# A change to a kernel

A Trainium2 kernel in raw Bass. Each change is traced through the code before it is run; then its result is given, and at the end why.

## The inputs

From the reference program:

~~~python
kernel_name = 'mk_adaln_ffn_d1_seqx_r4_bf0c65'
~~~

The reference program's inputs, by name, type and shape:

~~~text
x: float32 [32, 64, 1024]
cond_128: float32 [32, 128]
fside_S_0: float32 [64]
L0_cond_weight: float32 [64, 16, 9]
L0_cond_c_weight: float32 [64, 128]
L0_ffn_A_w: float32 [512, 1024]
L0_ffn_B_w: float32 [1024, 512]
L0_ffn_Wq_w: float32 [16, 1024]
L0_ffn_keys: float32 [64, 16]
~~~

## The kernel

This version passes the check below. Parts that the changes do not touch are left out, as marked.

~~~python
from contextlib import ExitStack
import concourse.bass as bass
from concourse import mybir
ALU = mybir.AluOpType
ACT = mybir.ActivationFunctionType
F32 = mybir.dt.float32
F32R = mybir.dt.float32r
P = 128
TAKEN = -float(2**127)
SCALING = 2.0
# ... lines 11 to 16 stand in the diff
NH = NN // 2
CI = 16
R = 8
LB = 128
NM = LB + 1
LK = LB // 2
L = 1024
J = 512
RD = 16
JQ = J + RD
HB = JQ // 2
E = 64
RANK = 8
JC = J // P
D = 128
SMALL_CW, SMALL_C, SMALL_B, SMALL_K, SMALL_KH, SMALL_M = 0, 64, 96, 100, 164, 228
SMALL = 229
def adaln_ffn(nc, x_blocks, x_rows, conv_w, a_wq, b_w, small, out):
    with ExitStack() as ctx:
        def sb(name, shape, dt=F32):
            return ctx.enter_context(nc.sbuf_tensor(name, shape, dt))
        def ps(name, shape):
            return ctx.enter_context(nc.psum_tensor(name, shape, F32))
        def sem(name):
            return ctx.enter_context(nc.semaphore(name))
# ... lines 42 to 58 stand in the diff
        h_t = sb("h_t", [P, R, P])
        h_hi = sb("h_hi", [P, 2, R, P], F32R)
        h_lo = sb("h_lo", [P, 2, R, P], F32R)
        a_raw = sb("a_raw", [P, R, JQ])
        a_hi = sb("a_hi", [P, R, JQ], F32R)
        a_lo = sb("a_lo", [P, R, JQ], F32R)
# ... lines 65 to 75 stand in the diff
        q_hi = sb("q_hi", [P, 2 * RD], F32R)
        q_c = sb("q_c", [P, 2 * RD], F32R)
        q_f = sb("q_f", [P, P])
# ... lines 79 to 88 left out
        e_top = sb("e_top", [P, E])
# ... lines 90 to 95 stand in the diff
        p_z = ps("p_z", [P, 2, 512])
        p_out = ps("p_out", [P, 2, 512])
        p_t = ps("p_t", [P, 512])
        s_ones = sem("s_ones")
        s_iz = sem("s_iz")
        s_ident = sem("s_ident")
        s_w = [sem(f"s_w{g}") for g in range(NG)]
# ... lines 103 to 109 stand in the diff
        s_keys = sem("s_keys")
        s_st = [sem(f"s_st{k}") for k in range(XN)]
        s_whi = sem("s_whi")
        s_wlo = sem("s_wlo")
        s_wlop = sem("s_wlop")
        s_blop = sem("s_blop")
        s_xhi = sem("s_xhi")
        s_xlo = sem("s_xlo")
        s_xd = sem("s_xd")
        s_ws = sem("s_ws")
        s_wshi = sem("s_wshi")
        s_wslo = sem("s_wslo")
        s_cs = sem("s_cs")
        s_cu = sem("s_cu")
        s_conv = sem("s_conv")
        s_hc = sem("s_hc")
        s_tr = sem("s_tr")
# ... lines 127 to 129 left out
        s_alo = sem("s_alo")
# ... lines 131 to 148 left out
        s_qtp = sem("s_qtp")
        s_qt = sem("s_qt")
# ... lines 151 to 155 left out
        s_zg = sem("s_zg")
        s_zt = sem("s_zt")
        s_zo = sem("s_zo")
        s_zi = sem("s_zi")
        s_zthi = sem("s_zthi")
        s_ztlo = sem("s_ztlo")
        s_out = sem("s_out")
        s_added = sem("s_added")
        block = ctx.enter_context(nc.Block())
# ... lines 165 to 172 left out
        def x_split_count(t, half=1):
            return 2 * t + half + 1 if t < 2 else t + 3
        BP = 4
# ... lines 176 to 178 left out
            return (s_blo, c) if c else (s_blop, BP)
# ... lines 180 to 186 stand in the diff
            if t == 1:
# ... lines 188 to 194 stand in the diff
            return (s_hc, t + 2) if t < TW else (s_conv, 2 * t + ab + 1)
        def conv_rows(t, half=1):
            if t == 0 and half:
                return p_conv[:, 2, :].rearrange("q (ab kn) -> q ab kn", ab=2)
            return p_out[:] if t == 1 else p_conv[:, 0:2, 0:256] if t == 0 else p_conv[:, 0:2, :]
        def z_bank(t, k):
            return (p_out if t == 1 else p_z)[:, k, :]
        def u_bank(pair):
            return p_z[:, 0, :] if pair else p_t[:]
        def scores_at(t):
            return z_bank(t, 0)[:, HB:HB + (2 if t >= TS else 1) * E]
        def parts(t):
            if t == NT - 1:
                return ((p_out[:, 0, :], 0, 512), (p_out[:, 1, 0:256], 512, 768), (p_z[:, 0, 0:256], 768, 1024))
            return ((p_out[:, 0, :], 0, 512), (p_out[:, 1, :], 512, 1024))
# ... lines 210 to 219 stand in the diff
                else:
                    sp.wait_ge(*b_lo_done(t))
# ... lines 222 to 234 stand in the diff
            load_blocks(3)
            sp.dma_start(sm[:, SMALL_KH:SMALL], small[:, SMALL_KH:SMALL]).then_inc(s_keys, 16)
            sp.dma_start(w_raw[:, 1], conv_w[:, 1]).then_inc(s_w[1], 16)
# ... lines 238 to 245 stand in the diff
                    sp.wait_ge(s_zi, 16 * (t - 1))
                for tb in range(4):
                    sp.dma_start(z_dram[t % 2, :, :, tb, :].rearrange("q jl x -> jl q x"),
# ... lines 249 to 261 stand in the diff
            z_in(1)
            load_rows(1)
            load_rows(2)
            load_rows(3)
            z_out(2)
# ... lines 267 to 293 stand in the diff
            pool.wait_ge(s_iz, 1)
            nc.gpsimd.affine_select(out=ident[:], in_=ident[:], compare_op=ALU.not_equal, fill=1.0, base=0,
# ... lines 296 to 313 left out
        def _(act):
            def high(dst, src, s):
                nc.scalar.activation(dst, src, ACT.Copy).then_inc(s, 1)
            def split_w(g):
# ... lines 318 to 324 stand in the diff
                else:
                    act.wait_ge(*x_come(t))
                if t >= 2:
                    act.wait_ge(s_conv, 2 * (t - 1))
                if t >= TW:
                    act.wait_ge(s_xd, 2 * (t - TW + 1))
                high(x_part(x_hi[:, t % 2], t, half), x_raw(t, half), s_xhi)
            def sum_w(g):
# ... lines 333 to 339 stand in the diff
                    act.wait_ge(s_u, 1)
                if t >= 2:
                    act.wait_ge(s_tr, 2 * (t - 1))
                samples = NH if t == 0 else NN
                for n in range(samples):
                    sample = n + NH * half if t == 0 else n
                    at = t % TG * NN + sample
# ... lines 347 to 367 left out
            def split_a(r):
                act.wait_ge(s_a[r], 16)
                high(a_hi[:, r, :], a_raw[:, r, :], s_ahi)
            def split_b(c):
# ... lines 372 to 382 stand in the diff
                    act.wait_ge(s_qz, 1)
                if 1 <= i < TS:
                    act.wait_ge(s_qtp, i)
                if i > TS:
                    act.wait_ge(s_qd, i - TS)
                query = z_bank(i, 1)[:, J - HB:HB]
                if i < TS:
                    high(q_w[:, 0:RD], query, s_q)
                else:
                    high(q_s[:].rearrange("t (k d) -> t k d", k=2), query.unsqueeze(1).to_broadcast([P, 2, RD]), s_q)
            def copy_q(i):
                act.wait_ge(s_qtp, i + 1)
                high(q_f[:], p_t[:, 0:P], s_qt)
            def split_q(i):
                act.wait_ge(s_qd, i - TS + 1)
                high(q_hi[:], q_x[:], s_qhi)
            def spread_q(i):
                act.wait_ge(s_qlo, i - TS + 1)
# ... lines 401 to 403 left out
                for b in range(4):
                    block = slice(32 * b, 32 * b + 32)
# ... lines 406 to 453 left out
            take_q(3)
# ... lines 455 to 461 stand in the diff
                else:
                    split_q(i)
                    spread_q(i)
# ... lines 465 to 480 stand in the diff
            def direct(t, half, ab, k, first, last):
                w, x = ((w_hi, x_hi), (w_hi, x_lo), (w_lo, x_hi))[k]
                blocks = x[:, t % 2, half * XG:(half + 1) * XG] if t == 0 else x[:, t % 2, 0:XS]
                samples = NH if t == 0 else NN
                even, odd = blocks[:, 0:samples * (LK + 1)], blocks[:, samples * (LK + 1):]
                for s, part in enumerate((odd, even[:, samples:]) if ab else (even[:, 0:samples * LK], odd)):
                    mm = nc.tensor.matmul(conv_rows(t, half)[:, ab, :], w[:, t // TG % 2, s, :], part,
# ... lines 488 to 532 left out
            def conv_products(t, dst, ws, part, onto):
                for k, (w, x) in enumerate(((ws[0], x_hi), (ws[1], x_hi), (ws[0], x_lo))):
                    if x is x_lo:
                        pe.wait_ge(*x_lo_done(t))
                    mm = nc.tensor.matmul(dst, w, x[:, t % 2, part * XO:(part + 1) * XO], start=k == 0 and not onto,
                                          stop=k == 2, skip_group_check=onto)
                return mm
            def conv_sum(t):
                g = t // TG
                if t == TW or t % TG == 0:
                    pe.wait_ge(s_wshi, g)
                    pe.wait_ge(s_wslo, g)
                    pe.wait_ge(s_whi, g + 1)
                    pe.wait_ge(*w_lo_done(g))
                pe.wait_ge(s_xhi, x_split_count(t))
                if t == TW:
# ... lines 549 to 561 stand in the diff
                if chunks[0] == 0:
                    if k == 0 and 1 in banks:
# ... lines 564 to 567 left out
                            pe.wait_ge(*rows_done(1))
# ... lines 569 to 575 stand in the diff
                for r in chunks:
                    if t == 0 and k == 0:
                        pe.wait_ge(*a_hi_done(r))
                    if t == 0 and k == 2:
                        pe.wait_ge(s_alo, r + 1)
                    for b in banks:
                        mm = nc.tensor.matmul(z_bank(t, b)[:, 0:HB], h[:, t % 2, r, :], a[:, r, b * HB:(b + 1) * HB],
                                              start=k == 0 and r == 0, stop=k == 2 and r == R - 1)
                        if k == 2 and r == R - 1:
                            mm.then_inc(s_zq if b else s_z, 1)
            def turn_q(i):
                pe.wait_ge(s_q, i + 1)
                if i == 0:
                    pe.wait_ge(s_ident, 1)
                    pe.wait_ge(s_u, 1)
                if i >= 1:
                    pe.wait_ge(s_qt, i)
                nc.tensor.transpose(p_t[:, 0:P], q_w[:], ident[:]).then_inc(s_qtp, 1)
            def scores(i):
                if i < TS:
                    pe.wait_ge(s_qt, i + 1)
                else:
                    pe.wait_ge(s_qsp, i - TS + 1)
# ... lines 599 to 602 left out
            def out_high(t, k):
# ... lines 604 to 633 stand in the diff
            conv(1)
# ... lines 635 to 656 left out
            out_high(0, 1)
# ... lines 658 to 684 stand in the diff
            out_part(NT - 1, 2)
        @block.vector
        def _(dve):
            def low(dst, src, hi, s):
# ... lines 689 to 709 stand in the diff
                dve.wait_ge(*rows_done(t, part))
# ... lines 711 to 713 left out
                if t == 0:
                    half = slice(part * NH, (part + 1) * NH)
# ... lines 716 to 729 left out
            def round_a(r):
                dve.wait_ge(s_a[r], 16)
                nc.vector.tensor_copy(a_hi[:, r, :], a_raw[:, r, :]).then_inc(s_ahd, 1)
            def split_b(c):
                dve.wait_ge(s_bhi, c + 1)
# ... lines 735 to 742 stand in the diff
            def turn_q(i):
# ... lines 744 to 794 left out
            def turn_z(i):
                dve.wait_ge(s_zg, 2 * (i + 1))
                if i >= 1:
                    dve.wait_ge(s_zo, 64 * i)
                nc.vector.transpose(z_t.rearrange("p (q c tl) -> p c q tl", q=4, c=JC),
# ... lines 800 to 810 stand in the diff
                nc.vector.tensor_tensor(u[:, gs], u_bank(pair)[:, 0:2 * P].rearrange("c (g n) -> c g n", n=P)[:, :, 0:32],
                                        sm[:, SMALL_B + 2 * pair:SMALL_B + 2 * pair + 2].unsqueeze(2).to_broadcast([P, 2, 32]),
                                        ALU.add).then_inc(s_u, 1)
# ... lines 814 to 879 left out
            turn_h(4, 0)
# ... lines 881 to 889 stand in the diff
                top_first(i)
# ... lines 891 to 920 stand in the diff
                    split_h(i + 2)
                if TS <= i + 1 < NT:
# ... lines 923 to 931 stand in the diff
            add(NT - 1, 2)
def laid_out(x, cond, bias, conv_w, cond_w, A_w, B_w, Wq_w, keys):
# ... lines 934 to 936 left out
    blocks = padded.reshape(32 // NN, NN, NG, CI, NM, R).transpose(2, 0, 3, 5, 1, 4).reshape(NT, P, NN, NM)
# ... lines 938 to 941 left out
    x_blocks = np.concatenate([halves, by_kind(blocks[1:])], axis=0)
# ... lines 943 to 961 left out
    for row in range(0, P, 2 * RD):
# ... lines 963 to 967 left out
def kernel(**inputs):
# ... lines 969 to 975 stand in the diff
        arrays[f"in_{name}"] = a
# ... lines 977 to 980 left out
    rows = r.results[0]["out_dram"].reshape(NG, 32 // NN, NN, CI, L)
    return np.ascontiguousarray(rows.transpose(1, 2, 0, 3, 4).reshape(32, 64, L))
~~~

## The check

Each version is built for the chip and then run in the instruction-level simulator with its race detector on. The run must end, and the outputs must be finite and agree with the reference within bounds. A version can fail by a data race, a semaphore race, a deadlock, NaN or inf, wrong values, a read of memory that it has not written, or a refusal by the build. The simulator fills memory that was never written with NaN and refuses most reads of bytes that still belong to an earlier tile. The race detector takes semaphore waits and drains, with what follows from them, as order. Queue order serves between TensorE's matmuls and transposes, except in the row-tile case below; on another engine it does not order a compute instruction's write after an earlier compute instruction's read, whatever the distance. It also counts as data races, when nothing orders them, two engines on one PSUM bank and 32-partition quadrant, reads included; two matmuls from different row tiles of one tiling mode into one bank and quadrant; and two Pool instructions in which different Q7 cores both read or both write the same 16 partitions, the cores being counted from each operand's start partition. A wait on an engine's compute instruction covers its earlier compute instructions. Most reads of SBUF or PSUM bytes last written under another tensor's name are refused, padding included.

## Change 1, to the kernel above

~~~diff
--- before.py
+++ after.py
@@ -11,6 +11,9 @@
 NT = 16
 TW = 5
 TS = 4
+FP = 6
+NP = 4
+LD = FP + 2 * NP
 NN = 8
 NG = 4
 TG = NT // NG
@@ -42,17 +45,17 @@
         XB, XN = 3, 4
         XE, XO = NN * (LK + 1), NN * LK
         XS, XG = XE + XO, NH * NM
+        XW = XS + XO
         ident = sb("ident", [P, P])
-        ones = sb("ones", [P, P])
-        x_blk = sb("x_blk", [P, XB, XS + 2 * XO])
+        x_blk = sb("x_blk", [P, XB * XS])
         x_hi = sb("x_hi", [P, 2, 3 * XO], F32R)
         x_lo = sb("x_lo", [P, 2, 3 * XO], F32R)
         x_nat = sb("x_nat", [P, XN, L])
         b_raw = x_nat
-        w_raw = sb("w_raw", [P, NG, 2, P])
+        w_raw = sb("w_raw", [P, 2, 2, P])
         w_hi = sb("w_hi", [P, 2, 2, P], F32R)
         w_lo = sb("w_lo", [P, 2, 2, P], F32R)
-        ws_raw = sb("ws_raw", [P, NG, P])
+        ws_raw = sb("ws_raw", [P, P])
         ws_hi = sb("ws_hi", [P, 2, P], F32R)
         ws_lo = sb("ws_lo", [P, 2, P], F32R)
         h_c = sb("h_c", [P, 2, NN, LB])
@@ -65,11 +68,13 @@
         b_hi = sb("b_hi", [P, JC, L], F32R)
         b_lo = sb("b_lo", [P, JC, L], F32R)
         sm = sb("sm", [P, SMALL])
-        cw = sb("cw", [P, NG, R, CI])
+        cw = h_t[:, 0:NG, :].rearrange("d g (r c) -> d g r c", c=CI)
+        ones = h_t[:, NG, :]
         u = sb("u", [P, NG, 32])
-        z_g = sb("z_g", [P, J])
-        zt_hi = sb("zt_hi", [P, 2, JC, P], F32R)
-        zt_lo = sb("zt_lo", [P, 2, JC, P], F32R)
+        zt_hi = sb("zt_hi", [P, 7, 2, P], F32R)
+        zt_lo = sb("zt_lo", [P, 7, 2, P], F32R)
+        bt_hi = sb("bt_hi", [P, 4, 2, J], F32R)
+        bt_lo = sb("bt_lo", [P, 4, 2, J], F32R)
         q_w = sb("q_w", [P, P])
         q_s = sb("q_s", [P, 2 * RD])
         q_x = sb("q_x", [P, 2 * RD])
@@ -90,6 +95,10 @@
         e_sum = sb("e_sum", [P, 1])
         e_inv = sb("e_inv", [P, 1])
         z_t = a_raw[:, 2, 0:J]
+        z_g = a_raw[:, 7, 0:J]
+        b_sums = (a_raw[:, 3:5, 0:J], a_raw[:, 5:7, 0:J], h_c[:, 0].rearrange("p (a n) k -> p a (n k)", a=2))
+        z_sums = h_c[:, 0].rearrange("p (s tb) x -> p s tb x", s=2)
+        w_late = h_c[:, 1, 0:4].rearrange("p (g s) q -> p g s q", g=2)
         zt_raw = [a_raw[:, b, 0:J].rearrange("p (tb c tl) -> p tb c tl", tb=4, c=JC) for b in range(2)]
         z_dram = nc.dram_tensor("z_dram", (2, 4, 32, 4, P), F32, kind="Internal").ap()
         p_conv = ps("p_conv", [P, 3, 512])
@@ -103,7 +112,36 @@
         s_x0 = [sem(f"s_x0{h}") for h in range(2)]
         s_x1 = [sem(f"s_x1{h}") for h in range(2)]
         s_xb = [sem(f"s_xb{k}") for k in range(XB)]
+        s_xe = [sem(f"s_xe{k}") for k in range(2)]
         s_xn = [sem(f"s_xn{k}") for k in range(XN)]
+        s_bt = [sem(f"s_bt{k}") for k in range(4)]
+        s_btsum = sem("s_btsum")
+        s_bthi = sem("s_bthi")
+        s_btlo = sem("s_btlo")
+        s_zsum = sem("s_zsum")
+        s_z1hi = sem("s_z1hi")
+        s_z1lo = sem("s_z1lo")
+        s_z12hi = sem("s_z12hi")
+        s_z12lo = sem("s_z12lo")
+        s_z34hi = sem("s_z34hi")
+        s_z34lo = sem("s_z34lo")
+        s_z22hi = sem("s_z22hi")
+        s_z22lo = sem("s_z22lo")
+        s_p1 = sem("s_p1")
+        s_p2 = sem("s_p2")
+        s_p3 = sem("s_p3")
+        s_p4 = sem("s_p4")
+        s_p5 = sem("s_p5")
+        s_p6 = sem("s_p6")
+        s_p7 = sem("s_p7")
+        s_xy = sem("s_xy")
+        s_yz = sem("s_yz")
+        s_zx = sem("s_zx")
+        s_vadd = sem("s_vadd")
+        s_c11 = sem("s_c11")
+        s_c12 = sem("s_c12")
+        s_c21 = sem("s_c21")
+        s_c22 = sem("s_c22")
         s_a = [sem(f"s_a{r}") for r in range(R)]
         s_b = [sem(f"s_b{c}") for c in range(JC)]
         s_small = sem("s_small")
@@ -180,7 +218,31 @@
         def x_lo_done(t, half=1):
             return s_xlo, x_split_count(t, half)
         def x_come(t):
+            if t >= TW:
+                return s_xe[t % 2], 16 * ((t - TW) // 2 + 1)
             return s_xb[t % XB], 16 * (t // XB + (t % XB == 2))
+        def x_slot(t):
+            return x_blk[:, t % 2 * XW:(t % 2 + 1) * XW] if t >= TW else x_blk[:, t % XB * XS:(t % XB + 1) * XS]
+        def w_src(g):
+            return w_raw[:, g] if g < 2 else w_late[:, g - 2]
+        def out_count(t, k):
+            return 2 * (t if t < FP else t - 2 * NP) + k + 1
+        def zt_first(t):
+            return 4 * (t % 2)
+        def zt_of(tile):
+            return zt_raw[tile % 2].rearrange("j tb c tl -> j c tb tl")
+        def zt_half(tile, half):
+            return a_raw[:, tile % 2, 0:J].rearrange("j (tb x) -> j tb x", tb=4)[:, :, 64 * half:64 * half + 64]
+        def zt_at(zt, first, count):
+            return zt[:, first:first + count].rearrange("j b c (tb tl) -> j (b c) tb tl", tb=4)
+        def sums_at(s):
+            return z_sums[:, s].rearrange("j tb (c tl) -> j c tb tl", c=JC)
+        def pair_banks(m):
+            if m == NP - 1:
+                return p_conv[:, 0, :], p_conv[:, 1, :], p_conv[:, 2, :], p_t[:]
+            return p_out[:, 0, :], p_out[:, 1, :], p_conv[:, 2, :], p_t[:]
+        def rows_come(t):
+            return s_xn[t % XN], 16 * (t // XN + 1)
         def x_part(x, t, half):
             if t == 0:
                 return x[:, half * XG:(half + 1) * XG]
@@ -188,7 +250,7 @@
                 return x[:, XE:XS] if half else x[:, 0:XE]
             return x[:, 0:XS] if t < TW else x[:, 0:3 * XO]
         def x_raw(t, half):
-            return x_part(x_blk[:, t % XB] if t < TW else x_blk[:, t % XB, XE:], t, half)
+            return x_part(x_slot(t) if t < TW else x_slot(t)[:, NN:], t, half)
         def rows_done(t, ab=1):
             if t == 0:
                 return s_hc, ab + 1
@@ -210,10 +272,14 @@
         @block.sync
         def _(sp):
             def load_blocks(t):
-                if t >= XB:
+                if t >= TW:
+                    last = max(t - 2, TW - 1)
+                    sp.wait_ge(s_xhi, x_split_count(last))
+                    sp.wait_ge(*x_lo_done(last))
+                elif t >= XB:
                     sp.wait_ge(s_xhi, x_split_count(t - XB))
                     sp.wait_ge(*x_lo_done(t - XB))
-                sp.dma_start(x_blk[:, t % XB, 0:XS], x_blocks[t]).then_inc(s_xb[t % XB], 16)
+                sp.dma_start(x_slot(t)[:, 0:XS], x_blocks[t]).then_inc(x_come(t)[0], 16)
             def load_rows(t):
                 if t >= XN:
                     sp.wait_ge(s_st[t % XN], 32 * (t // XN))
@@ -222,13 +288,19 @@
                 sp.dma_start(x_nat[:, t % XN, :], x_rows[t]).then_inc(s_xn[t % XN], 16)
             def store(t, k):
                 _, lo, hi = parts(t)[k]
-                sp.wait_ge(s_added, 2 * t + k + 1)
+                sp.wait_ge(s_added, out_count(t, k))
                 sp.dma_start(out[t][:, lo:hi], x_nat[:, t % XN, lo:hi]).then_inc(s_st[t % XN], 16)
+            def store_half(m, row, col, s):
+                t, cols = FP + 2 * m + row, slice(col * J, (col + 1) * J)
+                sp.wait_ge(s, m + 1)
+                sp.dma_start(out[t][:, cols], x_nat[:, t % XN, cols]).then_inc(s_st[t % XN], 16)
+            def load_b(k, rows, half):
+                sp.dma_start(b_sums[k % 3], b_w[:, 2 * rows:2 * rows + 2, half * J:(half + 1) * J]).then_inc(s_bt[k], 16)
             sp.dma_start(w_raw[:, 0], conv_w[:, 0]).then_inc(s_w[0], 16)
             for h in range(2):
-                sp.dma_start(x_part(x_blk[:, 0], 0, h), x_part(x_blocks[0], 0, h)).then_inc(s_x0[h], 16)
+                sp.dma_start(x_part(x_slot(0), 0, h), x_part(x_blocks[0], 0, h)).then_inc(s_x0[h], 16)
             for h in range(2):
-                sp.dma_start(x_part(x_blk[:, 1], 1, h), x_part(x_blocks[1], 1, h)).then_inc(s_x1[h], 16)
+                sp.dma_start(x_part(x_slot(1), 1, h), x_part(x_blocks[1], 1, h)).then_inc(s_x1[h], 16)
             load_blocks(2)
             for r in range(R):
                 sp.dma_start(a_raw[:, r, :], a_wq[:, r]).then_inc(s_a[r], 16)
@@ -238,8 +310,6 @@
             for c in range(JC):
                 sp.dma_start(b_raw[:, c, :], b_w[:, c]).then_inc(s_b[c], 16)
             load_blocks(4)
-            for g in range(2, NG):
-                sp.dma_start(w_raw[:, g], conv_w[:, g]).then_inc(s_w[g], 16)
             def z_out(t):
                 sp.wait_ge(s_zt, t + 1)
                 if t >= 2:
@@ -249,13 +319,17 @@
                                  z_t[32 * tb:32 * tb + 32].rearrange("p (q x) -> p q x", q=4)).then_inc(s_zo, 16)
             def z_in(t):
                 sp.wait_ge(s_zo, 64 * (t + 1))
-                if t >= 2:
+                if 2 <= t < FP + 2:
                     sp.wait_ge(s_ztlo, t - 1)
+                elif t >= FP + 2:
+                    m = (t - FP - 2) // 2
+                    sp.wait_ge(s_zsum, 3 * m + 3)
+                    sp.wait_ge(*((s_z22lo, m + 1) if t % 2 else (s_z1lo, m + 1)))
                 sp.dma_start(zt_raw[t % 2].rearrange("p tb c tl -> p (tb c tl)"),
                              z_dram[t % 2].rearrange("q jl tb x -> (q jl) (tb x)")).then_inc(s_zi, 16)
-            load_blocks(5)
             z_out(0)
             z_in(0)
+            load_blocks(5)
             load_blocks(6)
             load_rows(0)
             z_out(1)
@@ -267,27 +341,57 @@
             z_in(2)
             store(0, 0)
             for i in range(3, NT):
-                if i < NT - 2:
+                m = (i - FP - 3) // 2
+                if i == FP + 1:
+                    sp.wait_ge(s_btsum, 3)
+                    load_b(3, 1, 0)
+                if i <= FP + 1:
                     store(i - 3, 1)
+                elif i >= FP + 4 and i % 2 == 0:
+                    store_half(m, 0, 0, s_c11)
+                elif i >= FP + 5:
+                    store_half(m - 1, 1, 0, s_c21)
+                if i == NT - 1:
+                    load_rows(NT - 2)
+                    load_rows(NT - 1)
                 z_out(i)
                 if i + 4 < NT:
                     load_blocks(i + 4)
                 z_in(i)
-                if i >= NT - 2:
-                    store(i - 3, 1)
-                store(i - 2, 0)
-                if i + 1 < NT:
+                if i == 3:
+                    sp.wait_ge(s_alo, R)
+                    load_b(0, 0, 0)
+                    load_b(1, 0, 1)
+                    sp.wait_ge(s_tr, 2 * TW)
+                    load_b(2, 1, 1)
+                    for g in range(2, NG):
+                        sp.dma_start(w_src(g), conv_w[:, g]).then_inc(s_w[g], 16)
+                if i <= FP + 1:
+                    store(i - 2, 0)
+                elif i == FP + 2:
+                    store(FP - 1, 1)
+                elif i % 2 == 0:
+                    store_half(m, 0, 1, s_c12)
+                    store_half(m, 1, 1, s_c22)
+                if i <= FP:
                     load_rows(i + 1)
-            store(NT - 3, 1)
-            for t in (NT - 2, NT - 1):
-                for k in range(len(parts(t))):
-                    store(t, k)
+                elif FP + 3 <= i < NT - 1 and i % 2:
+                    load_rows(i - 1)
+                    load_rows(i)
+            store_half(NP - 1, 0, 0, s_c11)
+            store_half(NP - 1, 0, 1, s_c12)
+            store_half(NP - 1, 1, 1, s_c22)
+            store(NT - 2, 0)
+            store_half(NP - 1, 1, 0, s_c21)
+            store(NT - 2, 1)
+            for k in range(len(parts(NT - 1))):
+                store(NT - 1, k)
             for k in range(XN):
                 last = NT - XN + k
                 sp.wait_ge(s_st[k], 32 * (last // XN) + 16 * len(parts(last)))
         @block.gpsimd
         def _(pool):
-            nc.gpsimd.memset(ones[:], 1.0).then_inc(s_ones, 1)
+            nc.gpsimd.memset(ones, 1.0).then_inc(s_ones, 1)
             nc.gpsimd.memset(ident[:], 0.0).then_inc(s_iz, 1)
             nc.gpsimd.memset(q_w[:], 0.0).then_inc(s_qz, 1)
             nc.gpsimd.memset(q_t[:].bitcast(F32), 0.0).then_inc(s_qtz, 1)
@@ -318,7 +422,7 @@
                 act.wait_ge(s_w[g], 16)
                 if g >= 2:
                     act.wait_ge(s_conv, 2 * TG * (g - 1))
-                high(w_hi[:, g % 2], w_raw[:, g], s_whi)
+                high(w_hi[:, g % 2], w_src(g), s_whi)
             def split_x(t, half=1):
                 if t < 2:
                     act.wait_ge((s_x0, s_x1)[t][half], 16)
@@ -333,7 +437,7 @@
                 act.wait_ge(s_ws, g)
                 if g >= 2:
                     act.wait_ge(s_conv, 2 * TG * (g - 1))
-                high(ws_hi[:, g % 2], ws_raw[:, g], s_wshi)
+                high(ws_hi[:, g % 2], ws_raw[:], s_wshi)
             def add_u(t, half=1):
                 act.wait_ge(s_conv, 2 * t + half + 1)
                 if t == 0:
@@ -372,11 +476,60 @@
                 act.wait_ge(s_b[c], 16)
                 high(b_hi[:, c, :], b_raw[:, c, :], s_bhi)
             def split_z(t):
-                if t >= 2:
-                    act.wait_ge(s_out, 2 * (t - 1))
+                if t == LD:
+                    act.wait_ge(s_p2, NP)
+                elif t == LD + 1:
+                    act.wait_ge(s_p3, NP)
+                elif t >= 2:
+                    act.wait_ge(s_out, out_count(t - 2, 1))
                 act.wait_ge(s_zi, 16 * (t + 1))
-                high(zt_hi[:, t % 2].rearrange("j c (tb tl) -> j c tb tl", tb=4), zt_raw[t % 2].rearrange("j tb c tl -> j c tb tl"),
-                     s_zthi)
+                high(zt_at(zt_hi, zt_first(t), 2), zt_of(t), s_zthi)
+            def split_z1(m):
+                if m:
+                    act.wait_ge(s_p2, m)
+                else:
+                    act.wait_ge(s_out, out_count(FP - 2, 1))
+                act.wait_ge(s_zi, 16 * (FP + 2 * m + 1))
+                high(zt_at(zt_hi, 0, 2), zt_of(FP + 2 * m), s_z1hi)
+            def split_z12(m):
+                if m:
+                    act.wait_ge(s_p6, m)
+                act.wait_ge(s_zsum, 3 * m + 2)
+                high(zt_at(zt_hi, 2, 2), sums_at(1), s_z12hi)
+            def split_z34(m):
+                if m:
+                    act.wait_ge(s_p3, m)
+                else:
+                    act.wait_ge(s_out, out_count(FP - 1, 1))
+                act.wait_ge(s_zsum, 3 * m + 3)
+                high(zt_at(zt_hi, 4, 2), sums_at(0), s_z34hi)
+            def split_z22(m):
+                if m:
+                    act.wait_ge(s_p4, m)
+                act.wait_ge(s_zi, 16 * (FP + 2 * m + 2))
+                high(zt_at(zt_hi, 6, 1), zt_of(FP + 2 * m + 1)[:, 2:4], s_z22hi)
+            def split_bt(k):
+                act.wait_ge(s_btsum, k + 1)
+                high(bt_hi[:, k], b_sums[(0, 0, 1, 2)[k]], s_bthi)
+            def copy_xy(m):
+                x, y, _, _ = pair_banks(m)
+                act.wait_ge(s_p1, m + 1)
+                if m == 0:
+                    act.wait_ge(s_added, out_count(FP - 1, 1))
+                elif m < NP - 1:
+                    act.wait_ge(s_c12, m)
+                high(y, x, s_xy)
+            def copy_yz(m):
+                _, y, _, z = pair_banks(m)
+                act.wait_ge(s_p6, m + 1)
+                if m:
+                    act.wait_ge(s_c21, m)
+                high(z, y, s_yz)
+            def copy_zx(m):
+                x, _, _, z = pair_banks(m)
+                act.wait_ge(s_p7, m + 1)
+                act.wait_ge(s_c11, m + 1)
+                high(x, z, s_zx)
             def take_q(i):
                 act.wait_ge(s_zq, i + 1)
                 if i == 0:
@@ -455,7 +608,8 @@
             split_z(1)
             split_h(4)
             for i in range(3, NT):
-                if i > 3 and i != NT - 2:
+                m = (i - FP - 3) // 2
+                if i > 3:
                     take_q(i)
                 if i < TS:
                     copy_q(i)
@@ -465,16 +619,39 @@
                 if i + 2 < NT:
                     add_u_shared(i + 2)
                 exp(i)
-                split_z(i - 1)
+                if i >= FP + 4 and i % 2 == 0:
+                    copy_zx(m)
+                if FP + 3 <= i < NT - 1 and i % 2:
+                    copy_xy(m)
+                if i == NT - 2:
+                    copy_xy(NP - 1)
+                if i <= FP:
+                    split_z(i - 1)
+                if i == FP + 1:
+                    split_z1(0)
+                if i >= FP + 2 and i % 2 == 0:
+                    split_z12((i - FP - 2) // 2)
+                if FP + 3 <= i < NT - 1 and i % 2:
+                    split_z34(m)
+                    split_z22(m)
                 if i + 3 < NT:
                     split_x(i + 3)
                 if i in (5, 7):
                     split_w(i // 2)
                     sum_w(i // 2)
-                if i == NT - 3:
-                    take_q(NT - 2)
                 if i + 2 < NT:
                     split_h(i + 2)
+                if FP - 2 <= i < FP + 2:
+                    split_bt(i - FP + 2)
+                if FP + 3 <= i < NT - 1 and i % 2:
+                    split_z1(m + 1)
+                    copy_yz(m)
+                if i == NT - 2:
+                    split_z34(NP - 1)
+                    split_z22(NP - 1)
+            copy_yz(NP - 1)
+            split_z(NT - 2)
+            copy_zx(NP - 1)
             split_z(NT - 1)
         @block.tensor
         def _(pe):
@@ -549,13 +726,13 @@
                     pe.wait_ge(*rows_done(t - 1))
                 else:
                     pe.wait_ge(s_tr, 2 * t)
-                conv_products(t, p_conv[:, 1, :], (ws_hi[:, g % 2, :], ws_lo[:, g % 2, :]), 0, False).then_inc(s_cs, 1)
+                conv_products(t, p_conv[:, 1, :], (ws_hi[:, g % 2, :], ws_lo[:, g % 2, :]), 1, False).then_inc(s_cs, 1)
             def conv_pair(t):
                 g = t // TG
                 pe.wait_ge(s_cu, t - TW + 1)
                 for ab in range(2):
                     conv_products(t, p_conv[:, ab, :], (w_hi[:, g % 2, ab, :], w_lo[:, g % 2, ab, :]),
-                                  1 + ab, True).then_inc(s_conv, 1)
+                                  2 * (1 - ab), True).then_inc(s_conv, 1)
             def conv(t):
                 conv_direct(t, (0, 2, 1))
             def z_product(t, k, banks, chunks):
@@ -569,7 +746,9 @@
                         if t == 2:
                             pe.wait_ge(s_zg, 2)
                         if t >= 3:
-                            pe.wait_ge(s_zg, 2 * t)
+                            pe.wait_ge(s_zg, 2 * t - 1)
+                    if k == 0 and 1 not in banks and t >= 3:
+                        pe.wait_ge(s_zg, 2 * t)
                     if k == 1 and 1 in banks:
                         pe.wait_ge(s_hlo, t + 1)
                 h, a = ((h_hi, a_hi), (h_lo, a_hi), (h_hi, a_lo))[k]
@@ -604,30 +783,87 @@
                 dst, start, stop = parts(t)[k]
                 cols = slice(start, stop)
                 if k == 0:
-                    pe.wait_ge(s_zthi, t + 1)
-                    pe.wait_ge(s_ztlo, t + 1)
-                if k < 2 and t >= 1:
-                    pe.wait_ge(s_added, 2 * (t - 1) + k + 1)
+                    pe.wait_ge(s_zthi, out_count(t, 1) // 2)
+                    pe.wait_ge(s_ztlo, out_count(t, 1) // 2)
+                if t == LD:
+                    pe.wait_ge((s_c22, s_c12)[k], NP - 1)
+                elif k < 2 and t >= 1:
+                    pe.wait_ge(s_added, out_count(t - 1, k))
                 if t == 0:
                     pe.wait_ge(s_zg, 4)
                 for c in range(JC):
                     if t == 0 and k == 0:
                         pe.wait_ge(s_bhi, c + 1)
-                    nc.tensor.matmul(dst, zt_hi[:, t % 2, c, :], b_hi[:, c, cols], start=c == 0, stop=False)
-                    nc.tensor.matmul(dst, zt_lo[:, t % 2, c, :], b_hi[:, c, cols], start=False, stop=False)
+                    block = zt_first(t) + c // 2
+                    nc.tensor.matmul(dst, zt_hi[:, block, c % 2, :], b_hi[:, c, cols], start=c == 0, stop=False)
+                    nc.tensor.matmul(dst, zt_lo[:, block, c % 2, :], b_hi[:, c, cols], start=False, stop=False)
             def out_low(t, k):
                 dst, start, stop = parts(t)[k]
                 for c in range(JC):
                     if t == 0 and k == 0:
                         pe.wait_ge(*b_lo_done(c))
-                    mm = nc.tensor.matmul(dst, zt_hi[:, t % 2, c, :], b_lo[:, c, start:stop], start=False, stop=c == JC - 1)
+                    mm = nc.tensor.matmul(dst, zt_hi[:, zt_first(t) + c // 2, c % 2, :], b_lo[:, c, start:stop], start=False, stop=c == JC - 1)
                 mm.then_inc(s_out, 1)
             def out_part(t, k):
                 out_high(t, k)
                 out_low(t, k)
+            def b_part(rows, half):
+                at = slice(2 * rows, 2 * rows + 2), slice(half * J, (half + 1) * J)
+                return b_hi[:, at[0], at[1]], b_lo[:, at[0], at[1]]
+            def b_sum(k, m):
+                if m == 0:
+                    pe.wait_ge(s_bthi, k + 1)
+                    pe.wait_ge(s_btlo, k + 1)
+                return bt_hi[:, k], bt_lo[:, k]
+            def product(dst, block, part, onto):
+                high, low = part
+                for c in range(2):
+                    nc.tensor.matmul(dst, zt_hi[:, block, c, :], high[:, c, :], start=c == 0 and not onto, stop=False,
+                                     skip_group_check=onto)
+                    nc.tensor.matmul(dst, zt_lo[:, block, c, :], high[:, c, :], start=False, stop=False, skip_group_check=onto)
+                for c in range(2):
+                    mm = nc.tensor.matmul(dst, zt_hi[:, block, c, :], low[:, c, :], start=False, stop=c == 1, skip_group_check=onto)
+                return mm
+            def product_1(m):
+                pe.wait_ge(s_z1hi, m + 1)
+                pe.wait_ge(s_z1lo, m + 1)
+                if m == 0:
+                    pe.wait_ge(s_added, out_count(FP - 1, 0))
+                elif m < NP - 1:
+                    pe.wait_ge(s_c22, m)
+                else:
+                    pe.wait_ge(s_tr, 2 * NT)
+                product(pair_banks(m)[0], 0, b_part(0, 0), False).then_inc(s_p1, 1)
+            def product_5(m):
+                pe.wait_ge(s_z12hi, m + 1)
+                pe.wait_ge(s_z12lo, m + 1)
+                if m:
+                    pe.wait_ge(s_vadd, m)
+                product(pair_banks(m)[2], 2, b_sum(0, m), False).then_inc(s_p5, 1)
+            def product_2(m):
+                pe.wait_ge(s_xy, m + 1)
+                product(pair_banks(m)[0], 1, b_part(1, 0), True).then_inc(s_p2, 1)
+            def product_6(m):
+                if m == NP - 1:
+                    pe.wait_ge(s_z12hi, m + 1)
+                    pe.wait_ge(s_z12lo, m + 1)
+                pe.wait_ge(s_xy, m + 1)
+                product(pair_banks(m)[1], 3, b_sum(1, m), True).then_inc(s_p6, 1)
+            def product_7(m):
+                pe.wait_ge(s_z34hi, m + 1)
+                pe.wait_ge(s_z34lo, m + 1)
+                pe.wait_ge(s_yz, m + 1)
+                product(pair_banks(m)[3], 4, b_sum(2, m), True).then_inc(s_p7, 1)
+            def product_3(m):
+                product(pair_banks(m)[1], 5, b_part(1, 1), True).then_inc(s_p3, 1)
+            def product_4(m):
+                pe.wait_ge(s_z22hi, m + 1)
+                pe.wait_ge(s_z22lo, m + 1)
+                pe.wait_ge(s_zx, m + 1)
+                product(pair_banks(m)[3], 6, b_sum(3, m), True).then_inc(s_p4, 1)
             pe.wait_ge(s_ones, 1)
             for _ in range(7):
-                nc.tensor.matmul(p_t[:, 0:P], ones[:], ones[:], start=True, stop=True)
+                nc.tensor.matmul(p_t[:, 0:P], ones, ones, start=True, stop=True)
             products_u(0)
             products_u(1)
             conv_first()
@@ -658,27 +894,50 @@
             out_low(0, 0)
             out_low(0, 1)
             for i in range(3, NT):
+                m = (i - FP - 3) // 2
                 for k in range(3):
                     z_product(i, k, (1,), range(R))
+                if TS <= i < NT - 2:
+                    conv_sum(i + 2)
                 z_product(i, 0, (0,), range(R))
                 z_product(i, 1, (0,), range(R))
                 if i < TS:
                     turn_q(i)
                 z_product(i, 2, (0,), range(R))
-                if i + 2 < NT:
+                if i < TS:
                     conv_sum(i + 2)
                 scores(i)
-                if i >= NT - 2:
-                    out_part(i - 3, 1)
-                if i < NT - 1:
+                if i <= FP:
                     out_part(i - 2, 0)
-                if i + 2 < NT:
                     conv_pair(i + 2)
-                if i < NT - 3:
                     out_part(i - 2, 1)
-            out_part(NT - 3, 0)
-            out_part(NT - 3, 1)
-            out_part(NT - 2, 0)
+                elif i <= FP + 2:
+                    out_part(FP - 1, i - FP - 1)
+                    conv_pair(i + 2)
+                elif i == NT - 2:
+                    product_7(m)
+                    product_3(m)
+                    product_1(NP - 1)
+                    product_4(m)
+                elif i == NT - 1:
+                    product_6(m)
+                    product_5(m)
+                    product_2(m)
+                    product_7(m)
+                    product_3(m)
+                    out_part(NT - 2, 0)
+                    product_4(m)
+                elif i % 2:
+                    product_1(m)
+                    product_5(m)
+                    conv_pair(i + 2)
+                    product_2(m)
+                    product_6(m)
+                else:
+                    product_7(m)
+                    product_3(m)
+                    conv_pair(i + 2)
+                    product_4(m)
             out_part(NT - 2, 1)
             out_part(NT - 1, 0)
             out_part(NT - 1, 1)
@@ -689,21 +948,23 @@
                 nc.vector.tensor_tensor(dst, src, hi.bitcast(F32), ALU.subtract).then_inc(s, 1)
             def split_w(g):
                 dve.wait_ge(s_whi, g + 1)
-                low(w_lo[:, g % 2], w_raw[:, g], w_hi[:, g % 2], s_wlo)
+                low(w_lo[:, g % 2], w_src(g), w_hi[:, g % 2], s_wlo)
             def split_x(t, half=1):
                 dve.wait_ge(s_xhi, x_split_count(t, half))
                 low(x_part(x_lo[:, t % 2], t, half), x_raw(t, half), x_part(x_hi[:, t % 2], t, half), s_xlo)
             def sum_w(g):
                 dve.wait_ge(s_w[g], 16)
-                nc.vector.tensor_tensor(ws_raw[:, g], w_raw[:, g, 0], w_raw[:, g, 1], ALU.add).then_inc(s_ws, 1)
+                nc.vector.tensor_tensor(ws_raw[:], w_src(g)[:, 0], w_src(g)[:, 1], ALU.add).then_inc(s_ws, 1)
             def split_ws(g):
                 dve.wait_ge(s_wshi, g)
-                low(ws_lo[:, g % 2], ws_raw[:, g], ws_hi[:, g % 2], s_wslo)
+                low(ws_lo[:, g % 2], ws_raw[:], ws_hi[:, g % 2], s_wslo)
             def differ(t, ab):
                 if ab == 0:
                     dve.wait_ge(*x_come(t))
-                blocks = x_blk[:, t % XB]
-                nc.vector.tensor_tensor(blocks[:, XS + ab * XO:XS + (ab + 1) * XO], blocks[:, ab * NN:ab * NN + XO],
+                else:
+                    dve.wait_ge(s_xd, 2 * (t - TW) + 1)
+                blocks = x_slot(t)
+                nc.vector.tensor_tensor(blocks[:, NN:XE] if ab else blocks[:, XS:XW], blocks[:, ab * NN:ab * NN + XO],
                                         blocks[:, XE:XS], ALU.subtract).then_inc(s_xd, 1)
             def turn_h(t, part):
                 h_rows = h_t[:].rearrange("l k (n c) -> l n k c", n=NN)
@@ -735,8 +996,43 @@
                 low(b_lo[:, c, :], b_raw[:, c, :], b_hi[:, c, :], s_blo)
             def split_z(t):
                 dve.wait_ge(s_zthi, t + 1)
-                low(zt_lo[:, t % 2].rearrange("j c (tb tl) -> j c tb tl", tb=4), zt_raw[t % 2].rearrange("j tb c tl -> j c tb tl"),
-                    zt_hi[:, t % 2].rearrange("j c (tb tl) -> j c tb tl", tb=4), s_ztlo)
+                low(zt_at(zt_lo, zt_first(t), 2), zt_of(t), zt_at(zt_hi, zt_first(t), 2), s_ztlo)
+            def split_z1(m):
+                dve.wait_ge(s_z1hi, m + 1)
+                low(zt_at(zt_lo, 0, 2), zt_of(FP + 2 * m), zt_at(zt_hi, 0, 2), s_z1lo)
+            def split_z12(m):
+                dve.wait_ge(s_z12hi, m + 1)
+                low(zt_at(zt_lo, 2, 2), sums_at(1), zt_at(zt_hi, 2, 2), s_z12lo)
+            def split_z34(m):
+                dve.wait_ge(s_z34hi, m + 1)
+                low(zt_at(zt_lo, 4, 2), sums_at(0), zt_at(zt_hi, 4, 2), s_z34lo)
+            def split_z22(m):
+                dve.wait_ge(s_z22hi, m + 1)
+                low(zt_at(zt_lo, 6, 1), zt_of(FP + 2 * m + 1)[:, 2:4], zt_at(zt_hi, 6, 1), s_z22lo)
+            def sum_z31(m):
+                a = FP + 2 * m
+                dve.wait_ge(s_zi, 16 * (a + 2))
+                step = JQ + 64
+                ends = a_raw[:].rearrange("j r x -> j (r x)")[:, 0:2 * step].rearrange("j (s x) -> j s x", s=2)
+                ends = ends[:, :, 0:J].rearrange("j s (tb x) -> j s tb x", tb=4)[:, :, :, 0:64]
+                nc.vector.tensor_tensor(z_sums[:, :, :, 0:64], ends, zt_half(a + 1, 0).unsqueeze(1).to_broadcast([P, 2, 4, 64]),
+                                        ALU.subtract).then_inc(s_zsum, 1)
+            def sum_z2(m):
+                dve.wait_ge(s_zsum, 3 * m + 1)
+                nc.vector.scalar_tensor_tensor(out=z_sums[:, 1, :, 64:P], in0=zt_half(FP + 2 * m, 0), scalar=-1.0,
+                                               in1=z_sums[:, 1, :, 0:64], op0=ALU.mult, op1=ALU.subtract).then_inc(s_zsum, 1)
+            def sum_z4(m):
+                dve.wait_ge(s_zsum, 3 * m + 2)
+                nc.vector.scalar_tensor_tensor(out=z_sums[:, 0, :, 64:P], in0=zt_half(FP + 2 * m, 1), scalar=-1.0,
+                                               in1=z_sums[:, 1, :, 64:P], op0=ALU.mult, op1=ALU.subtract).then_inc(s_zsum, 1)
+            def sum_b(k):
+                dst, other = ((0, 1), (0, 2), (1, 2), (2, 0))[k]
+                for load in ((0, 1), (2,), (), (3,))[k]:
+                    dve.wait_ge(s_bt[load], 16)
+                nc.vector.tensor_tensor(b_sums[dst], b_sums[dst], b_sums[other], ALU.add).then_inc(s_btsum, 1)
+            def split_bt(k):
+                dve.wait_ge(s_bthi, k + 1)
+                low(bt_lo[:, k], b_sums[(0, 0, 1, 2)[k]], bt_hi[:, k], s_btlo)
             def split_keys():
                 dve.wait_ge(s_khi, 2)
                 low(k_r[:, E:2 * E], sm[:, SMALL_KH:SMALL_KH + E], k_hi[:], s_klo)
@@ -800,11 +1096,37 @@
                                     z_g[:].rearrange("p (c q jl) -> p c q jl", c=JC, q=4)).then_inc(s_zt, 1)
             def add(t, k):
                 src, lo, hi = parts(t)[k]
-                dve.wait_ge(s_out, 2 * t + k + 1)
+                dve.wait_ge(s_out, out_count(t, k))
                 if k == 0:
-                    dve.wait_ge(s_xn[t % XN], 16 * (t // XN + 1))
+                    dve.wait_ge(*rows_come(t))
                 nc.vector.scalar_tensor_tensor(out=x_nat[:, t % XN, lo:hi], in0=src, scalar=SCALING,
                                                in1=x_nat[:, t % XN, lo:hi], op0=ALU.mult, op1=ALU.add).then_inc(s_added, 1)
+            def add_5(m):
+                a, cols = FP + 2 * m, slice(J, 2 * J)
+                dve.wait_ge(s_p5, m + 1)
+                dve.wait_ge(*rows_come(a))
+                dve.wait_ge(*rows_come(a + 1))
+                both = x_nat[:, a % XN:a % XN + 2, cols]
+                nc.vector.scalar_tensor_tensor(out=both, in0=pair_banks(m)[2].unsqueeze(1).to_broadcast([P, 2, J]), scalar=-SCALING,
+                                               in1=both, op0=ALU.mult, op1=ALU.add).then_inc(s_vadd, 1)
+            def add_half(m, row, col, bank, scale, s):
+                rows = x_nat[:, (FP + 2 * m + row) % XN, col * J:(col + 1) * J]
+                nc.vector.scalar_tensor_tensor(out=rows, in0=pair_banks(m)[bank], scalar=scale, in1=rows,
+                                               op0=ALU.mult, op1=ALU.add).then_inc(s, 1)
+            def add_11(m):
+                dve.wait_ge(s_p2, m + 1)
+                add_half(m, 0, 0, 0, SCALING, s_c11)
+            def add_12(m):
+                dve.wait_ge(s_vadd, m + 1)
+                dve.wait_ge(s_p3, m + 1)
+                add_half(m, 0, 1, 1, -SCALING, s_c12)
+            def add_22(m):
+                dve.wait_ge(s_vadd, m + 1)
+                dve.wait_ge(s_zx, m + 1)
+                add_half(m, 1, 1, 0, -SCALING, s_c22)
+            def add_21(m):
+                dve.wait_ge(s_p4, m + 1)
+                add_half(m, 1, 0, 3, SCALING, s_c21)
             def add_bias(pair):
                 gs = slice(2 * pair, 2 * pair + 2)
                 dve.wait_ge(s_up, pair + 1)
@@ -881,9 +1203,10 @@
             turn_h(4, 1)
             split_x(5)
             split_z(1)
+            add(0, 0)
             split_h(4)
-            add(0, 0)
             for i in range(3, NT):
+                m = (i - FP - 3) // 2
                 if i + 3 < NT:
                     differ(i + 3, 0)
                 copy_scores(i)
@@ -891,30 +1214,56 @@
                 if i + 3 < NT:
                     differ(i + 3, 1)
                 take_first(i)
-                if i < NT - 3:
+                if i <= FP + 1:
                     add(i - 3, 1)
+                if FP + 5 <= i < NT - 1 and i % 2:
+                    add_21(m - 1)
                 top_second(i)
                 take_second(i)
                 weigh(i)
                 invert(i)
                 gate(i)
                 turn_z(i)
-                if i >= NT - 3:
-                    add(i - 3, 1)
                 if i + 2 < NT:
                     turn_h(i + 2, 0)
                     turn_h(i + 2, 1)
-                split_z(i - 1)
+                if i <= FP:
+                    split_z(i - 1)
                 if i == 3:
                     split_keys()
                 if i in (5, 7):
                     split_w(i // 2)
                     split_ws(i // 2)
-                add(i - 2, 0)
+                if i <= FP + 1:
+                    add(i - 2, 0)
+                if i == FP + 1:
+                    split_z1(0)
+                if i == FP + 2:
+                    sum_z31(0)
+                    add(FP - 1, 1)
+                    sum_z2(0)
+                    sum_z4(0)
+                elif i >= FP + 4 and i % 2 == 0:
+                    sum_z31(m + 1)
+                    add_12(m)
+                    sum_z2(m + 1)
+                    add_22(m)
+                    sum_z4(m + 1)
+                elif FP + 3 <= i < NT - 1:
+                    add_5(m)
+                    split_z34(m)
+                    split_z22(m)
+                    add_11(m)
+                if FP - 2 <= i < FP + 2:
+                    sum_b(i - FP + 2)
+                if i >= FP + 2 and i % 2 == 0:
+                    split_z12((i - FP - 2) // 2)
                 if i + 3 < NT:
                     split_x(i + 3)
                 if i in (4, 6):
                     sum_w(i // 2)
+                if i == NT - 2:
+                    split_z34(NP - 1)
                 if TS <= i + 1 < NT:
                     turn_q(i + 1)
                 if i < NT - 3:
@@ -923,9 +1272,21 @@
                     split_q(i + 1)
                 if i == NT - 3:
                     split_h(i + 2)
-            add(NT - 3, 1)
+                if FP - 2 <= i < FP + 2:
+                    split_bt(i - FP + 2)
+                if FP + 3 <= i < NT - 1 and i % 2:
+                    split_z1(m + 1)
+                if i == NT - 2:
+                    split_z22(NP - 1)
+                    add_21(NP - 2)
+            add_5(NP - 1)
+            add_11(NP - 1)
+            split_z(NT - 2)
+            add_12(NP - 1)
+            add_22(NP - 1)
             split_z(NT - 1)
             add(NT - 2, 0)
+            add_21(NP - 1)
             add(NT - 2, 1)
             add(NT - 1, 0)
             add(NT - 1, 1)
@@ -969,7 +1330,7 @@
     import numpy as np
     import concourse.bacc as bacc
     from concourse.bass_utils import run_bass_kernel_spmd
-    nc = bacc.Bacc("TRN2", target_bir_lowering=False, num_devices=1)
+    nc = bacc.Bacc("TRN2", target_bir_lowering=False, num_devices=1, dynamic_dma_scratch_size=1024)
     arrays, args = {}, []
     for name, a in laid_out(*(np.asarray(inputs[n]) for n in _INS)).items():
         a = np.ascontiguousarray(a)
~~~

### Trace

1. Hunks in order.
- Constants FP=6, NP=4, LD=14.
- Buffers: `x_blk` flattened to XB*XS, `w_raw` cut to two groups, `ws_raw` to one, `cw` and `ones` become views of `h_t`, `z_g` of `a_raw`, `zt_hi`/`zt_lo` grow to 7 blocks, `bt_hi`/`bt_lo` are new, `b_sums`, `z_sums`, `w_late` are views of `a_raw` and `h_c`.
- New semaphores s_xe, s_bt*, s_zsum, s_z*hi/lo, s_p1..7, s_c11..22.
- Helpers for slots, counts and `pair_banks`.
- SP: loads and stores reordered, `load_b` and `store_half` added.
- Pool: `ones` is now an AP.
- ACT, PE, DVE: tiles 6..13 go in four pairs through seven products and bank copies. `differ` works in place.
- Scratch size set to 1024.

2. `x_blk` space: XE=520, XO=512, XS=1032, XW=1544. Two late slots take 3088 of 3096 elements. Tile 5 sits at 1544..3088, over early slots 1 and 2; tile 6 sits at 0..1544. `load_blocks(5)` and `(6)` take `last = max(t - 2, TW - 1)` = 4 and wait for the high and low splits of tile 4, which cover the tiles before. Tile 7 waits for tile 5. Nothing is overwritten early.

3. `differ`: ab=0 writes [1032:1544] from [0:512] and [520:1032]. ab=1 writes [8:520] from itself and the odd part, after `dve.wait_ge(s_xd, 2 * (t - TW) + 1)`, so the earlier read of [0:512] is finished. `x_raw` starts at NN=8, so part 0 is the ab=1 difference, part 1 the odd samples, part 2 the ab=0 difference. `conv_sum` now takes part 1 and `conv_pair` takes `2 * (1 - ab)`. These match. `x_come`: t=5 is s_xe[1] at 16, t=6 is s_xe[0] at 16, t=7 is s_xe[1] at 32, in agreement with the loads.

4. `cw` and `ones` inside `h_t`: could `turn_h(0)` overwrite them before PE reads them? It waits on `rows_done`, that is s_hc, which ACT raises after s_conv. PE issues the warm-up and `products_u` before `conv_first`, and a wait on PE covers its earlier instructions. The name is `h_t` throughout. The writer of `cw` is left out.

5. `a_raw` rows: 0 and 1 are `zt_raw`, 2 is `z_t`, 3:5 and 5:7 are `b_sums`, 7 is `z_g`. Loads 0 and 1 wait `s_alo` 8, after the last reading of the raw rows. Load 2 (`h_c[:, 0]`) and `w_late` (`h_c[:, 1]`) wait `s_tr` 10, when tiles 0..4 have been transposed. At i=8 `sum_z31(0)` overwrites `h_c[:, 0]`; the low split of `bt` 3 was at i=7, and `differ(11, 1)` waits on a later DVE increment before that write. The race question ends there.

6. Z sums. In `sum_z31`, step=592: s=0 starts at row 0, s=1 at row 1 plus 64, and the last tb ends at 592+384+64=1040=528+512, inside row 1. With A11, A12 from the even tile and A21, A22 from the odd one:
- block 2 = A22-A21
- block 3 = A21-A11-A22
- block 4 = A11-A21
- block 5 = A11+A22-A21-A12
- block 6 = A22
- blocks 0, 1 = A11, A12.
All operands of `sum_z31` have three free dimensions, as the low splits do.

7. B sums. `load_b` gives (0,0,0)=B11 to b_sums[0], (1,0,1)=B12 to b_sums[1], (2,1,1)=B22 to b_sums[2]. By hand through `sum_b`:
- k=0: b0 = B11+B12
- k=1: b0 = B11+B12+B22
- k=2: b1 = B12+B22.
At i=7 SP waits `s_btsum` 3 and calls `load_b(3, 1, 0)`, which writes `b_sums[k % 3]`; 3 % 3 = 0, so B21 replaces b0. Then k=3, pair (2, 0), gives b2 = B22+B21. Is this the operand that product 4 needs?

8. Outputs of one pair. x becomes P1, y is copied from x, x += P2: C11 is right. y += P6, z is copied from y, z += P7, y += P3, x is copied from z, z += P4; P5 is subtracted from the second column half of both rows.
- P1+P6+P5 = -A11·B12 + (A21-A11-A22)·B22. Adding P3 gives -(A11·B12+A12·B22), and `add_12` negates it: right.
- Adding P7 instead gives -(A21·B12+A22·B22), and `add_22` negates it: right.
- C21 = P1+P6+P7+P4 = A21·B11 - A22·(B11+B12+B22) + P4. To become A21·B11+A22·B21, P4 must be A22·(B11+B12+B22+B21).
The code's P4 is A22·(B21+B22). The left half of every odd tile 7, 9, 11, 13 is therefore off by -2·A22·(B11+B12). Had B21 landed in b_sums[2], with b0 left at B11+B12+B22, the pair (2, 0) would have given the needed sum. `b_w` is the plain B in `out_high`, so no hidden sign explains it.

9. Does that load also race? The last readers of b0 before that load are the ACT and DVE splits of `bt` 1 at i=5. DVE waits `s_bthi` 2 there, and `sum_b(2)` at i=6 raises `s_btsum` to 3 later. Order holds, and all bytes are written, so the result is finite and wrong.

10. PSUM bits. `product_7` adds without start onto p_t, written by ACT. The Trainium skill says ACT writes do not set the bits and that a matmul overwrites where they are clear. PE's writers of p_t ahead of it cover columns 0:128 (transposes) and up to 228 (`products_u`). Columns 256:512 may be clear for m=0; part of the PE code is left out. If so, this is again a finite wrong value. y (`p_out[:, 1]`, or `p_conv[:, 1]` for m=3) was fully written by matmuls before.

11. Deadlock places. `z_in(8)` waits `s_zsum` 3, raised at i=8 after `z_in(7)`, which waits s_ztlo 6, raised at i=6. `z_in(9)` waits `s_z22lo` 1, at i=9; `add_5(0)` before it needs rows 6 and 7, loaded by i=6. `z_in(14)` waits s_zsum 12 and s_z1lo 4, reached at i=14 and i=13. `load_rows(14)` and `(15)` at i=15 wait 96 on their slots; rows 10 and 11 have both halves stored by then. No cycle shows.

12. Bank reuse: `copy_zx` waits `s_c11`, `copy_yz` waits `s_c21`, `product_5` waits `s_vadd`, `product_1(3)` waits `s_tr` 32 for the conv banks. Each closes. The SBUF total cannot be formed, as allocations are left out.

13. Weighing: the certain fault on every schedule is step 8, the wrong B sum for product 4, which spoils a quarter of the outputs of tiles 6..13 by an amount the size of the signal. The p_t bits would only add to the same kind of failure. No race, hang or unwritten read was found ahead of it. The forecast is wrong values.

Verdict before the run: it gives wrong values (chance of passing: 4 in 100).

### Result

The version deadlocked.

~~~text
DeadlockException: Deadlock detected!
simulate(): machine quiescent with 6 timeline(s) still parked — deadlock:
  Core 0: DVE is stuck at I-3549 (TensorTensor, kernel.py:948): s_zthi (Sem217) is 8 and must be >= 15. Everything found on this core that adds to it has run; ACT I-997 (Activation, kernel.py:420) is the last in program order.
  Core 0: PL is stuck at I-3586 (EventSemaphore, just after kernel.py:412): barrier_Pool_Activation_PE_DVE_SP_gather (Sem96) is 1 and must be >= 4. PE I-3579 (Drain, just after kernel.py:805) would add 1, but comes 70 instructions after I-2576, where PE is stuck; 2 more instructions would add to it.
  Core 0: PE is stuck at I-2576 (EventSemaphore, just before kernel.py:798): s_ztlo (Sem218) is 6 and must be >= 7. DVE I-3549 (TensorTensor, kernel.py:948) would add 1, but DVE is stuck at it; 1 more instruction would add to it.
  Core 0: ACT is stuck at I-3578 (EventSemaphore, just after kernel.py:420): barrier_Pool_Activation_PE_DVE_SP_release (Sem97) is 0 and must be >= 1. PL I-3587 (EventSemaphore) would add 4, but comes 1 instruction after I-3586, where PL is stuck.
  Core 0: SP is stuck at I-351 (DMACopy, kernel.py:296): s_c12 (Sem148) is 3 and must be >= 4. DVE I-3552 (TensorScalarPtr, kernel.py:1114) would add 1, but comes 2 instructions after I-3549, where DVE is stuck.
~~~

## Trying a fix

DVE waits at kernel.py:948 for `s_zthi` 15 while it holds 8. ACT's `split_z` adds one for tiles 0 to 5, then for 14 and 15: eight in all, because tiles 6 to 13 signal other semaphores. The change kept `dve.wait_ge(s_zthi, t + 1)`, which asks 15 for tile 14. PE's `s_ztlo` 7 and SP's `s_c12` 4 hang behind it. The repair needs the renumbered count that `out_high` uses: 7 and 8. Two value faults stood behind it. Step 8's holds: the fourth B load must replace B22 in `b_sums[2]` and leave the running sum in `b_sums[0]`. Step 10's is likely: after `turn_q(3)`, `p_t` columns 128 to 511 may have clear bits, so a full-width matmul must set them before `copy_yz(0)`.

~~~diff
--- before.py
+++ after.py
@@ -296,5 +296,5 @@
                 sp.dma_start(out[t][:, cols], x_nat[:, t % XN, cols]).then_inc(s_st[t % XN], 16)
             def load_b(k, rows, half):
-                sp.dma_start(b_sums[k % 3], b_w[:, 2 * rows:2 * rows + 2, half * J:(half + 1) * J]).then_inc(s_bt[k], 16)
+                sp.dma_start(b_sums[min(k, 2)], b_w[:, 2 * rows:2 * rows + 2, half * J:(half + 1) * J]).then_inc(s_bt[k], 16)
             sp.dma_start(w_raw[:, 0], conv_w[:, 0]).then_inc(s_w[0], 16)
             for h in range(2):
@@ -849,4 +849,6 @@
                     pe.wait_ge(s_z12lo, m + 1)
                 pe.wait_ge(s_xy, m + 1)
+                if m == 0:
+                    nc.tensor.matmul(p_t[:], zt_hi[:, 0, 0, :], b_hi[:, 0, 0:J], start=True, stop=True)
                 product(pair_banks(m)[1], 3, b_sum(1, m), True).then_inc(s_p6, 1)
             def product_7(m):
@@ -996,5 +998,5 @@
                 low(b_lo[:, c, :], b_raw[:, c, :], b_hi[:, c, :], s_blo)
             def split_z(t):
-                dve.wait_ge(s_zthi, t + 1)
+                dve.wait_ge(s_zthi, out_count(t, 1) // 2)
                 low(zt_at(zt_lo, zt_first(t), 2), zt_of(t), zt_at(zt_hi, zt_first(t), 2), s_ztlo)
             def split_z1(m):
~~~

The DVE waits become 7 and 8, both reached, so PE, SP and the barrier can finish. `s_btsum` 3 already follows the last reads of B22, and the last sum then holds all four blocks of B. The extra matmul follows PE's wait for `s_qt` 4 and precedes `copy_yz(0)` through `s_p6`. The risks are a left-out reader of `p_t`, and a race or value fault that the deadlock hid. A pass is more likely than not. Chance of passing: 77 in 100.

The patched version failed with a data race.

~~~text
RaceCondition: Single-core race (core 0)
WRITE(zt_hi) without proper synchronization with prior op READ(zt_hi) which is PE instruction #803, but this WRITE is only synchronized with PE instructions through #802.
Prior Instruction I-1989 :  PE Matmult wait:S[s_xy]>=1 out=[dt.float32@p_t_set:[[512, 128], [1, 512]]] in=[dt.float32r@b_hi_set:[[4096, 128], [1, 512]], dt.float32r@zt_hi_set:[[1792, 128], [1, 128]]] start_tensor_calc=True stop_tensor_calc=True tile_size=(128, 128) tile_position=(0, 0) 
Current Instruction I-785 : ACT Activation wait:S[s_zi]>=144 out=[dt.float32r@zt_hi_set:[[1792, 128], [1, 512]]] in=[dt.float32@a_raw_set:[[4224, 128], [32, 4], [128, 4], [1, 32]], 0, 1, 0] func=ActivationFunctionType.Copy  update:S[s_z1hi]++1
~~~

### A second try, on top of the first

The deadlock does not show in this run, which stops on a race that the first patch brought in. Its added matmul is PE #803 and reads `zt_hi[:, 0, 0, :]`. PE issues `product_2(0)` before `product_6(0)`, so the increment of `s_p2` covers only what stands before #803. ACT's `split_z1(1)` waits for `s_p2` 1 and then rewrites blocks 0 and 1 of `zt_hi`, with nothing to order it after #803. The slip is the choice of block. The matmul needs only written operands and all 512 columns, so it should read a block that stays in place until `s_p6`. Block 3 does: `product_6(0)` itself reads it, `product_5(0)` has already waited for `s_z12hi` 1, and `split_z12(1)` waits for `s_p6` 1 before it writes there.

~~~diff
--- before.py
+++ after.py
@@ -850,5 +850,5 @@
                 pe.wait_ge(s_xy, m + 1)
                 if m == 0:
-                    nc.tensor.matmul(p_t[:], zt_hi[:, 0, 0, :], b_hi[:, 0, 0:J], start=True, stop=True)
+                    nc.tensor.matmul(p_t[:], zt_hi[:, 3, 0, :], b_hi[:, 0, 0:J], start=True, stop=True)
                 product(pair_banks(m)[1], 3, b_sum(1, m), True).then_inc(s_p6, 1)
             def product_7(m):
~~~

The reader of block 3 now stands before the matmul that raises `s_p6`, and the only later writer of that block waits for it, so this race closes. `b_hi` is not rewritten after its splits, and the write to `p_t` is ordered as before. The risk left is a fault later in the run, in the pair pipeline or the tail, that neither stop has let the check reach, or wrong values. A pass remains more likely. Chance of passing: 77 in 100.

The patched version passed the check.

The pass confirms that the three mended places work together in the simulator; the patched version was not run on a chip. It cures the deadlock and the race, keeps the change, and adds one matmul. No run tested the B load or the `p_t` matmul alone, and the latter is a guess at left-out lines. "must replace B22 in `b_sums[2]`" is too strong: another free buffer, with `sum_b(3)` and `split_bt(3)` matched to it, would do.

## Why change 1 failed

A wait for at least a count can pass only if the increments in the program reach that count. Here the message and the code agree: every instruction that adds to `s_zthi` had run, and the count stood at 8, below the 15 that tile 14 asked. In the passing kernel ACT split every tile under `s_zthi`, so `t + 1` was the true count. A chip would hang as well, which the Trainium skill's page "Debugging Trainium Hangs" describes as an unsatisfiable semaphore wait.

The first patch's race has its own rule: an increment on a compute instruction covers its engine's compute instructions issued up to it, so a reader placed after the `s_p2` increment is not protected by a wait on it.

The trace in hindsight. Step 11 went wrong. It ended "No cycle shows" after checking the loads and `s_zsum`, but it never counted `s_zthi` at `split_z(NT - 2)`. The unchanged `dve.wait_ge(s_zthi, t + 1)` stands beside PE's new `pe.wait_ge(s_zthi, out_count(t, 1) // 2)`, and that contrast was the clue. Step 13 then ranked wrong values first, though a hang on every schedule comes before any comparison.

Step 8's algebra holds up on recount, but no run shows its fault alone. The patched version does not have it: its last B sum is the one that step 8 asks for.

Step 10's suspicion about the bits of `p_t` stays unproven, with some PE lines left out. The patched version writes all 512 columns of `p_t` in a matmul before `copy_yz(0)`, and no run tried it without that matmul once the deadlock was gone.

To carry over. When a change moves some loop trips off a semaphore onto new ones, total that semaphore's remaining increments and compare every wait on it, unchanged lines on each engine included. A wait still indexed by trip number can exceed the total.
